# A change to a kernel

A Trainium2 kernel in Tile for eight cores. Each change is traced through the code before it is run; then its result is given, and at the end why.

## The inputs

From the reference program:

~~~python
kernel_name = 'mk_conv_attn_hybrid_d2_conv_nhwc512_r2_369eb1'
~~~

The reference program's inputs, by name, type and shape, before any split over the cores:

~~~text
x: bfloat16 [8, 32, 32, 256]
L0_conv_w_qkv: bfloat16 [256, 768]
L0_conv_q_gamma: bfloat16 [32]
L0_conv_q_beta: bfloat16 [32]
L0_conv_k_gamma: bfloat16 [32]
L0_conv_k_beta: bfloat16 [32]
L1_attn_w_qkv: bfloat16 [768, 256]
L1_attn_w_agg: bfloat16 [256, 256]
L1_attn_b_agg: bfloat16 [256]
L1_ffn_gate_weight: bfloat16 [1, 256, 8]
L1_ffn_experts: bfloat16 [8, 256, 256]
~~~

## The kernel

This version passes the check below.

~~~python
import contextlib
import ml_dtypes
import numpy as np
import concourse.bass as bass
from concourse import mybir
from concourse.libnrt import get_dma_mask_from_physical, logical_to_physical_core_id
from concourse.libnrt import PhysicalAddress
F32 = mybir.dt.float32
BF = mybir.dt.bfloat16
I32 = mybir.dt.int32
ALU = mybir.AluOpType
ACT = mybir.ActivationFunctionType
AX = mybir.AxisListType
def input_shard_spec():
    return {"x": (("core_a", "core_b", "hbm"), None, None, None)}
def ub(ap, axis, n):
    a = ap.unsqueeze(axis)
    shape = list(a.shape)
    shape[axis] = n
    return a.broadcast_to(shape)
def flat(ap):
    return ap.rearrange("p a b -> p (a b)")
def kernel(tc, ins, outs):
    nc = tc.nc
    bf = ml_dtypes.bfloat16
    x_in = ins["x"]
    out = outs[0]
    eye = np.eye(128, dtype=np.float32)
    cen = np.kron(np.eye(4), np.eye(32) - 1.0 / 32)
    hm = np.kron(np.eye(4), np.ones((32, 1)) / 32)
    g8 = np.kron(np.eye(16), np.ones((8, 8)) / 8)
    blk = np.kron(np.eye(4), np.ones((32, 32)) / 1024)
    eidx_np = np.tile(np.arange(1, 9, dtype=np.float32)[None, None, :], (128, 8, 1)).reshape(128, 64)
    pm = np.stack([(np.arange(128) // 32) % 2 == 0, (np.arange(128) // 32) % 2 == 1], axis=1)
    sel2 = np.zeros((128, 2))
    sel2[32, 0] = 1.0
    sel2[96, 1] = 1.0
    offb = np.full((128, 8), 1e30)
    for t in range(8):
        offb[8 * t : 8 * t + 8, t] = 0.0
    cb_np = np.concatenate([eye, cen, hm, sel2, np.kron(np.eye(4), np.ones((32, 32)) / 32), offb], axis=1).astype(bf)
    cf_np = np.concatenate([g8, blk, eidx_np, eye, pm], axis=1).astype(np.float32)
    NR, RC = 5, 15
    cand_np = np.zeros((NR, RC, 8), np.float32)
    edge_np = np.zeros((NR, RC, 8), np.float32)
    span = 1.0
    for i in range(NR):
        edges = [0.0]
        for j in range(1, RC + 1):
            v = span * j / (RC + 1)
            ex = np.floor(np.log2(v))
            c = np.round(v / 2.0 ** (ex - 6)) * 2.0 ** (ex - 6)
            ex = np.floor(np.log2(c))
            cand_np[i, j - 1, :] = c
            edge_np[i, j - 1, :] = c + 2.0 ** (ex - 8)
            edges.append(edge_np[i, j - 1, 0])
        edges.append(span)
        span = float(np.max(np.diff(edges)))
    cand_np = np.tile(cand_np.reshape(1, -1), (128, 1))
    edge_np = np.tile(edge_np.reshape(1, -1), (128, 1)).astype(np.float32)
    ident8_np = np.repeat(eye[:, :, None], 8, axis=2).reshape(128, 1024)
    cg_d = nc.inline_tensor(np.concatenate([cand_np, ident8_np], axis=1).astype(bf), "cg_tab")
    ed_d = nc.inline_tensor(edge_np, "ed_tab")
    cf_d = nc.inline_tensor(cf_np, "cf_tab")
    cb_d = nc.inline_tensor(cb_np, "cb_tab")
    with contextlib.ExitStack() as st:
        cp = st.enter_context(tc.tile_pool(name="cp", bufs=1))
        wk = st.enter_context(tc.tile_pool(name="wk", bufs=2))
        ep = st.enter_context(tc.tile_pool(name="ep", bufs=3))
        sgp = st.enter_context(tc.tile_pool(name="sgp", bufs=3))
        V, S, P, T = nc.vector, nc.scalar, nc.gpsimd, nc.tensor
        pid = nc.sync.partition_id()
        x_sb = cp.tile([128, 8, 256], BF, name="x_sb")
        xv = x_in.rearrange("b h w c -> (b h w c)").rearrange("(p t c) -> p t c", p=128, t=8)
        cb = cp.tile([128, 398], BF, name="cb")
        nc.sync.dma_start(out=x_sb[:, 0:4, :], in_=xv[:, 0:4, :])
        nc.scalar.dma_start(out=cb[:], in_=cb_d[:, :])
        nc.sync.dma_start(out=x_sb[:, 4:8, :], in_=xv[:, 4:8, :])
        S.preload_act_table_set("natural_log_exp_and_others")
        w0 = cp.tile([128, 2, 768], BF, name="w0")
        nc.sync.dma_start(out=w0[:], in_=ins["L0_conv_w_qkv"].rearrange("(k p) e -> p k e", p=128))
        cf = cp.tile([128, 450], F32, name="cf")
        nc.sync.dma_start(out=cf[:], in_=cf_d[:, :])
        ident = cb[:, 0:128]
        cenm = cb[:, 128:256]
        hmask = cb[:, 256:260]
        hblk = cb[:, 262:390]
        gavg = cf[:, 0:128]
        blkm = cf[:, 128:256]
        eidx = cf[:, 256:320]
        ident_f = cf[:, 320:448]
        sel2 = cb[:, 260:262]
        pmask = cf[:, 448:450]
        offb = cb[0:64, 390:398]
        gb4 = cp.tile([4, 4, 32], BF, name="gb4")
        for i, k in enumerate(["L0_conv_q_gamma", "L0_conv_q_beta", "L0_conv_k_gamma", "L0_conv_k_beta"]):
            nc.sync.dma_start(out=gb4[i : i + 1, 0, :], in_=ins[k].rearrange("(o p) -> o p", o=1))
        w1n = cp.tile([128, 6, 256], BF, name="w1n")
        wan = cp.tile([128, 2, 256], BF, name="wan")
        P.tensor_copy(out=w1n[0:1, 0, 0:2], in_=w0[0:1, 0, 0:2])
        P.tensor_copy(out=wan[0:1, 0, 0:2], in_=w0[0:1, 0, 0:2])
        nc.sync.dma_start(out=w1n[:], in_=ins["L1_attn_w_qkv"].rearrange("(b p) d -> p b d", p=128))
        nc.sync.dma_start(out=wan[:], in_=ins["L1_attn_w_agg"].rearrange("(b p) d -> p b d", p=128))
        bagg = cp.tile([128, 256], BF, name="bagg")
        nc.sync.dma_start(out=bagg[:], in_=ins["L1_attn_b_agg"][:].partition_broadcast(128))
        gw = cp.tile([128, 2, 8], BF, name="gw")
        nc.sync.dma_start(out=gw[:], in_=ins["L1_ffn_gate_weight"].rearrange("o (k p) e -> p (o k) e", p=128))
        wx = cp.tile([128, 2, 8, 256], BF, name="wx")
        for k in range(2):
            P.tensor_copy(out=wx[0:1, k, 0, 0:2], in_=wan[0:1, 0, 0:2])
            nc.sync.dma_start(out=wx[:, k, :, :], in_=ins["L1_ffn_experts"][:, 128 * k : 128 * k + 128, :].rearrange("e p o -> p e o"))
        cg = cp.tile([128, NR * RC * 8 + 1024], BF, name="cg")
        nc.sync.dma_start(out=cg[:], in_=cg_d[:, :])
        edge = cp.tile([128, NR * RC * 8], F32, name="edge")
        nc.sync.dma_start(out=edge[:], in_=ed_d[:, :])
        warm = cp.tile([128, 512], BF, name="warm")
        V.memset(warm[:], 0.0)
        e5 = cp.tile([128, 1], F32, name="e5")
        V.memset(e5[:], 1e-5)
        ones_bf = cp.tile([128, 128], BF, name="ones_bf")
        V.memset(ones_bf[:], 1.0)
        vaug = cp.tile([128, 8, 8, 64], BF, name="vaug")
        P.memset(vaug[:, :, :, 32:64], 1.0)
        x1b = cp.tile([128, 8, 256], F32, name="x1b")
        zt = [cp.tile([128, 2, 512], BF, name=f"zt{h}") for h in range(2)]
        w1t = cp.tile([128, 2, 768], BF, name="w1t")
        wat = cp.tile([128, 2, 256], BF, name="wat")
        qt = [[cp.tile([128, 512], BF, name=f"qt{g}{h}") for h in range(2)] for g in range(2)]
        kz = [[[cp.tile([128, 512], BF, name=f"kz{g}{par}{h}") for h in range(2)] for par in range(2)] for g in range(2)]
        def rstd(dst, var, scale=1.0):
            S.activation(out=dst, in_=var, func=ACT.Ln, bias=e5[:], scale=scale)
            S.activation(out=dst, in_=dst, func=ACT.Exp, scale=-0.5)
        lt = st.enter_context(tc.tile_pool(name="lt", bufs=1))
        ps = st.enter_context(tc.tile_pool(name="ps", bufs=2, space=bass.MemoryType.PSUM))
        po = st.enter_context(tc.tile_pool(name="po", bufs=2, space=bass.MemoryType.PSUM))
        pm = st.enter_context(tc.tile_pool(name="pm", bufs=2, space=bass.MemoryType.PSUM))
        def misc(shape, dt, name):
            return pm.tile(shape, dt, name=name, tag="m")
        if True:
            pre = lt
            turn = [0]
            def b1(shape, dt, name):
                turn[0] ^= 1
                if turn[0]:
                    return po.tile(shape, dt, name=name, tag="o")
                return misc(shape, dt, name)
            def b2(shape, dt, name):
                return ps.tile(shape, dt, name=name, tag="s")
            def gp_pad(alloc):
                pad = alloc([128, 512], F32, "pad")
                return pad[:]
            wps = b2([128, 2, 512], F32, "wps")
            def warmup(n, rhs=None, into=None):
                rhs = warm[:] if rhs is None else rhs
                into = wps[:, 0, :] if into is None else into
                for i in range(n):
                    T.matmul(into[:, 0 : rhs.shape[1]], lhsT=warm[:, 0:128], rhs=rhs, start=True, stop=True)
            man = tc.manual_schedule(engines={mybir.EngineType.PE})
            man.__enter__()
            warmup(8)
            xp = [[b1([128, 512], BF, f"xp{k}{h}") for h in range(2)] for k in range(2)]
            bst = cp.tile([128, 2, 6], F32, name="bst")
            gm0 = cp.tile([128, 2], F32, name="gm0")
            gm1 = cp.tile([128, 2, 2], F32, name="gm1")
            for h in range(2):
                for k in range(2):
                    for t in range(4 * h, 4 * h + 4):
                        T.transpose(out=xp[k][h][:, 128 * (t % 4) : 128 * (t % 4) + 128], in_=x_sb[:, t, 128 * k : 128 * k + 128], identity=ident)
                V.bn_stats(out=bst[:, h, :], in_=xp[0][h][:])
                junk = wk.tile([128, 512], BF, name="junk")
                S.activation(out=junk[:], in_=xp[1][h][:], func=ACT.Square, scale=1.0 / 32, accum_out=gm1[:, h, 1:2])
                junk2 = wk.tile([128, 512], BF, name="junk")
                S.activation(out=junk2[:], in_=xp[1][h][:], func=ACT.Copy, scale=1.0 / 1024, accum_out=gm1[:, h, 0:1])
            V.bn_aggr(out=gm0[:], in_=bst[:])
            V.scalar_tensor_tensor(out=gm0[:, 1:2], in0=gm0[:, 0:1], scalar=gm0[:, 0:1], in1=gm0[:, 1:2], op0=ALU.mult, op1=ALU.add)
            w0t = pre.tile([128, 4, 256], BF, name="w0t", tag="w0t")
            w0c = pre.tile([128, 2, 512], BF, name="w0c", tag="w0c")
            wtp_ = b2([128, 4, 256], BF, "wtp")
            wtp = wtp_[:]
            for b in range(4):
                for k in range(2):
                    T.transpose(out=wtp[:, b, 128 * k : 128 * k + 128], in_=w0[:, k, 128 * b : 128 * b + 128], identity=ident)
            V.tensor_copy(out=w0t[:, 0:2, :], in_=wtp[:, 0:2, :])
            V.tensor_copy(out=w0t[:, 2:4, :], in_=wtp[:, 2:4, :])
            warmup(2)
            wcp = b2([128, 2, 512], F32, "wcp")
            for k in range(2):
                for b in range(4):
                    T.matmul(wcp[:, k, 128 * b : 128 * b + 128], lhsT=w0t[:, b, 128 * k : 128 * k + 128], rhs=cenm, start=True, stop=True)
            gp_ = b2([128, 2, 2], F32, "gp")
            gp = gp_[:]
            T.matmul(gp[:, 0, :], lhsT=gavg, rhs=gm0[:], start=True, stop=True)
            for h in range(2):
                T.matmul(gp[:, 1, :], lhsT=gavg, rhs=gm1[:, h, :], start=h == 0, stop=h == 1)
            wp = b2([128, 2, 1024], BF, "wp")
            for k in range(2):
                for b in range(6):
                    T.transpose(out=wp[:, k, 128 * b : 128 * b + 128], in_=w1n[:, b, 128 * k : 128 * k + 128], identity=ident)
                for b in range(2):
                    T.transpose(out=wp[:, k, 768 + 128 * b : 896 + 128 * b], in_=wan[:, b, 128 * k : 128 * k + 128], identity=ident)
            gs = cp.tile([128, 2, 2], F32, name="gs")
            V.tensor_copy(out=gs[:], in_=gp)
            gvar = cp.tile([128, 2], F32, name="gvar")
            for k in range(2):
                V.scalar_tensor_tensor(out=gvar[:, k : k + 1], in0=gs[:, k, 0:1], scalar=gs[:, k, 0:1], in1=gs[:, k, 1:2], op0=ALU.mult, op1=ALU.subtract)
            V.tensor_scalar(out=gvar[:], in0=gvar[:], scalar1=-1.0, scalar2=0.0, op0=ALU.mult, op1=ALU.max)
            grs = cp.tile([128, 2], F32, name="grs")
            rstd(grs[:], gvar[:])
            gnb = cp.tile([128, 2], F32, name="gnb")
            V.scalar_tensor_tensor(out=gnb[:], in0=gs[:, :, 0], scalar=-1.0, in1=grs[:], op0=ALU.mult, op1=ALU.mult)
            S.activation(out=w0c[:, 0, :], in_=wcp[:, 0, :], func=ACT.Copy)
            S.activation(out=w0c[:, 1, :], in_=wcp[:, 1, :], func=ACT.Copy)
            xn = [[pre.tile([128, 512], BF, name=f"xn{k}{h}") for h in range(2)] for k in range(2)]
            for h in range(2):
                for k in range(2):
                    if (h, k) == (1, 0):
                        S.activation(out=xn[k][h][:], in_=xp[k][h][:], func=ACT.Identity, scale=grs[:, k : k + 1], bias=gnb[:, k : k + 1])
                    else:
                        V.tensor_scalar(out=xn[k][h][:], in0=xp[k][h][:], scalar1=grs[:, k : k + 1], scalar2=gnb[:, k : k + 1], op0=ALU.mult, op1=ALU.add)
            V.tensor_copy(out=w1t[:], in_=wp[:, :, 0:768])
            V.tensor_copy(out=wat[:], in_=wp[:, :, 768:1024])
            P.tensor_copy(out=gb4[:, 1:4, :], in_=ub(gb4[:, 0, :], 1, 3))
            gbp = b1([128, 4], F32, "gbp")
            T.matmul(gbp[:], lhsT=gb4[:].rearrange("p a b -> p (a b)"), rhs=ident[0:4, 0:4], start=True, stop=True)
            gbf = cp.tile([128, 4], F32, name="gbf")
            V.tensor_copy(out=gbf[:], in_=gbp[:])
            mgk = cp.tile([128, 128], F32, name="mgk")
            P.tensor_scalar(out=mgk[:], in0=blkm, scalar1=gbf[:, 2:3], scalar2=None, op0=ALU.mult)
            mbk = cp.tile([128, 128], F32, name="mbk")
            P.tensor_scalar(out=mbk[:], in0=blkm, scalar1=gbf[:, 3:4], scalar2=None, op0=ALU.mult)
            bqb = cp.tile([128, 128], BF, name="bqb")
            P.tensor_scalar(out=bqb[:], in0=ones_bf[:], scalar1=gbf[:, 1:2], scalar2=None, op0=ALU.mult)
            vv = pre.tile([128, 8, 256], BF, name="vv", tag="E1")
            kr = pre.tile([128, 8, 256], BF, name="kr", tag="E0")
            qc = pre.tile([128, 2, 1024], BF, name="qc", tag="E2")
            ks = pre.tile([128, 2, 1024], BF, name="ks", tag="K")
            def by_channel(c0, h):
                pp = b1([128, 512], F32, "qp")
                for k in range(2):
                    T.matmul(pp[:], lhsT=w0c[:, k, c0 : c0 + 128], rhs=xn[k][h][:], start=k == 0, stop=k == 1)
                return pp
            for h in range(2):
                for g in range(2):
                    pp = by_channel(256 + 128 * g, h)
                    S.activation(out=ks[:, g, 512 * h : 512 * h + 512], in_=pp[:], func=ACT.Square)
            def variances(dst, sq):
                vp_ = b1([128, 8, 8], F32, "vp_")
                for t in range(8):
                    for g in range(2):
                        T.matmul(vp_[:, t, 4 * g : 4 * g + 4], lhsT=sq[:, g, 128 * t : 128 * t + 128], rhs=hmask, start=True, stop=True)
                rstd(dst[:], vp_[:])
            def kv_half(h, c0, w):
                pp = b2([128, 4, 256], F32, "kvp")
                for j in range(4):
                    for k in range(2):
                        T.matmul(pp[:, j, :], lhsT=xn[k][h][:, 128 * j : 128 * j + 128], rhs=w[:, k, c0 : c0 + 256], start=k == 0, stop=k == 1)
                return pp
            def v_half(h):
                V.tensor_copy(out=vv[:, 4 * h : 4 * h + 4, :], in_=kv_half(h, 512, w0)[:])
            def k_half(h):
                pp = kv_half(h, 256, w0c)
                for tp in range(2):
                    sl = slice(4 * h + 2 * tp, 4 * h + 2 * tp + 2)
                    V.tensor_tensor(
                        out=kr[:, sl, :].rearrange("p t (h d) -> p t h d", d=32),
                        in0=pp[:, 2 * tp : 2 * tp + 2, :].rearrange("p t (h d) -> p t h d", d=32),
                        in1=ub(krs[:, sl, :], 3, 32),
                        op=ALU.mult,
                    )
            qpp = {}
            def q_a(g, h):
                pp = by_channel(128 * g, h)
                sq = wk.tile([128, 512], BF, name="sq")
                S.activation(out=sq[:], in_=pp[:], func=ACT.Square)
                qpp[g, h] = (pp, sq)
            def q_b(g, h):
                pp, sq = qpp[g, h]
                vb = b1([128, 512], F32, "vb")
                T.matmul(vb[:], lhsT=hblk, rhs=sq[:], start=True, stop=True)
                rq = wk.tile([128, 512], F32, name="rq")
                rstd(rq[:], vb[:])
                V.tensor_tensor(out=qc[:, g, 512 * h : 512 * h + 512], in0=pp[:], in1=rq[:], op=ALU.mult)
            krs = cp.tile([128, 8, 8], F32, name="krs")
            v_half(0)
            v_half(1)
            variances(krs, ks)
            q_a(0, 0)
            k_half(0)
            q_b(0, 0)
            q_a(1, 0)
            k_half(1)
            q_b(1, 0)
            q_a(0, 1)
            sv = b1([128, 256], F32, "sv")
            for t in range(8):
                T.matmul(sv[:], lhsT=ones_bf[:], rhs=vv[:, t, :], start=t == 0, stop=t == 7)
            svm = cp.tile([128, 2, 128], F32, name="svm")
            V.tensor_tensor(out=svm[:], in0=sv[:].rearrange("p (g e) -> p g e", g=2), in1=ub(mbk[:], 1, 2), op=ALU.mult)
            dp = b2([128, 2, 128], F32, "dp")
            for g in range(2):
                for t in range(8):
                    T.matmul(dp[:, g, :], lhsT=kr[:, t, 128 * g : 128 * g + 128], rhs=vv[:, t, 128 * g : 128 * g + 128], start=t == 0, stop=t == 7)
            bd = cp.tile([128, 2, 128], BF, name="bd")
            bdf = cp.tile([128, 2, 128], F32, name="bdf")
            V.tensor_tensor(out=bdf[:], in0=dp[:], in1=ub(mgk[:], 1, 2), op=ALU.mult)
            V.tensor_tensor(out=bd[:], in0=bdf[:], in1=svm[:], op=ALU.add)
            bdq = cp.tile([128, 2, 128], BF, name="bdq")
            V.tensor_scalar(out=bdq[:], in0=bd[:], scalar1=gbf[:, 0:1], scalar2=None, op0=ALU.mult)
            q_b(0, 1)
            q_a(1, 1)
            x1 = pre.tile([128, 8, 256], F32, name="x1", tag="X")
            z1 = pre.tile([128, 8, 256], BF, name="z1")
            st1 = cp.tile([128, 8, 6], F32, name="st1")
            mv1 = cp.tile([128, 8, 2], F32, name="mv1")
            rs1 = cp.tile([128, 8], F32, name="rs1")
            nm1 = cp.tile([128, 8], F32, name="nm1")
            oxs = {}
            def out_mm(t):
                if t % 2 == 0:
                    oxs[t // 2] = (b1 if t < 4 else b2)([128, 2, 256], F32, "ox")
                ox = oxs[t // 2][:, t % 2, :]
                for g in range(2):
                    gsl = slice(128 * g, 128 * g + 128)
                    T.matmul(ox[:, gsl], lhsT=ident, rhs=x_sb[:, t, gsl], start=True, stop=False)
                    T.matmul(ox[:, gsl], lhsT=bqb[:], rhs=bd[:, g, :], start=False, stop=False)
                    T.matmul(ox[:, gsl], lhsT=qc[:, g, 128 * t : 128 * t + 128], rhs=bdq[:, g, :], start=False, stop=True)
            def norm1(tp):
                sl = slice(2 * tp, 2 * tp + 2)
                ox = oxs[tp][:]
                for j in range(2):
                    V.bn_stats(out=st1[:, 2 * tp + j, :], in_=ox[:, j, :])
                for j in range(2):
                    V.bn_aggr(out=mv1[:, 2 * tp + j, :], in_=st1[:, 2 * tp + j, :])
                rstd(rs1[:, sl], mv1[:, sl, 1])
                for j in range(2):
                    t = 2 * tp + j
                    V.tensor_scalar(out=z1[:, t, :], in0=ox[:, j, :], scalar1=mv1[:, t, 0:1], scalar2=rs1[:, t : t + 1], op0=ALU.subtract, op1=ALU.mult)
                S.activation(out=x1[:, sl, :], in_=ox, func=ACT.Copy)
                P.tensor_tensor(out=x1b[:, sl, :], in0=x1[:, sl, :], in1=ub(bagg[:], 1, 2), op=ALU.add)
            def proj(b, h):
                pp = misc([128, 512], F32, "pp")
                for k in range(2):
                    T.matmul(pp[:], lhsT=w1t[:, k, 128 * b : 128 * b + 128], rhs=zt[h][:, k, :], start=k == 0, stop=k == 1)
                return pp
            def q_out(g, h, eng):
                pp = proj(g, h)
                if eng is S:
                    S.activation(out=qt[g][h][:], in_=pp[:], func=ACT.Copy)
                else:
                    V.tensor_copy(out=qt[g][h][:], in_=pp[:])
            def k_out(g, h, engs):
                pp = proj(2 + g, h)
                for par in range(2):
                    if engs[par] is S:
                        S.activation(out=kz[g][par][h][:], in_=pp[:], func=ACT.Copy, scale=pmask[:, par : par + 1])
                    else:
                        V.tensor_scalar(out=kz[g][par][h][:], in0=pp[:], scalar1=pmask[:, par : par + 1], scalar2=None, op0=ALU.mult)
            def v_step(tp):
                vp = misc([128, 2, 256], F32, "vp")
                for j in range(2):
                    t = 2 * tp + j
                    for k in range(2):
                        T.matmul(vp[:, j, :], lhsT=zt[t // 4][:, k, 128 * (t % 4) : 128 * (t % 4) + 128], rhs=w1t[:, k, 512:768], start=k == 0, stop=k == 1)
                V.tensor_copy(out=vaug[:, 2 * tp : 2 * tp + 2, :, 0:32], in_=vp[:].rearrange("p t (h d) -> p t h d", d=32))
            def turn1(h, eng):
                zp = misc([128, 2, 512], BF, "zp")
                for j in range(4):
                    for k in range(2):
                        T.transpose(out=zp[:, k, 128 * j : 128 * j + 128], in_=z1[:, 4 * h + j, 128 * k : 128 * k + 128], identity=ident)
                if eng is S:
                    S.activation(out=zt[h][:], in_=zp[:], func=ACT.Copy)
                else:
                    V.tensor_copy(out=zt[h][:], in_=zp[:])
            for t in range(4):
                out_mm(t)
            q_b(1, 1)
            norm1(0)
            norm1(1)
            for t in range(4, 8):
                out_mm(t)
            norm1(2)
            norm1(3)
            wq = po.tile([128, 512], F32, name="pad", tag="o")
            warmup(6, into=wq[:])
            turn1(0, S)
            warmup(3, into=wq[:])
            q_out(0, 0, S)
            k_out(0, 0, (S, V))
            turn1(1, V)
            v_step(0)
            k_out(0, 1, (S, V))
            v_step(1)
            man.__exit__(None, None, None)
        sat = [cp.tile([128, 2, 512], BF, name=f"sat{h}") for h in range(2)]
        x2 = lt.tile([128, 8, 256], F32, name="x2", tag="X")
        z2 = lt.tile([128, 8, 256], BF, name="z2", tag="K")
        st2 = cp.tile([128, 8, 6], F32, name="st2")
        mv2 = cp.tile([128, 8, 2], F32, name="mv2")
        rs2 = cp.tile([128, 8], F32, name="rs2")
        nm2 = cp.tile([128, 8], F32, name="nm2")
        z2t = [cp.tile([128, 2, 512], BF, name=f"z2t{h}") for h in range(2)]
        yy = lt.tile([128, 8, 8, 256], BF, name="yy")
        kk = cp.tile([128, 8, 8], F32, name="kk")
        kx = cp.tile([128, 8, 8, 8], BF, name="kx")
        xh = lt.tile([128, 4, 256], BF, name="xh", tag="w0t")
        xl = lt.tile([128, 4, 256], BF, name="xl", tag="w0c")
        P.tensor_copy(out=xh[:], in_=x1b[:, 4:8, :])
        P.tensor_tensor(out=xl[:], in0=x1b[:, 4:8, :], in1=xh[:], op=ALU.subtract)
        inv_s = float(1.0 / np.sqrt(32.0))
        def scores(qh, g, pr, kt):
            sp = ps.tile([128, 2, 512], F32, name="sp", tag="s")
            for j in range(2):
                r = 64 * j
                T.matmul(
                    sp[:, j, :],
                    lhsT=kz[g][pr][kt // 4][r : r + 64, 128 * (kt % 4) : 128 * (kt % 4) + 128],
                    rhs=qt[g][qh][r : r + 64, :],
                    start=True,
                    stop=True,
                    tile_position=(r, 0),
                )
            return sp
        steps = [(qh, g, pr, kt) for qh in range(2) for g in range(2) for pr in range(2) for kt in range(8)]
        hooks = [[] for _ in range(80)]
        def normalise(i):
            qh, g, pr, _ = steps[i]
            ov = ovs[qh, g, pr]
            sf = sgp.tile([128, 512], F32, name="sf")
            V.tensor_copy(out=sf[:], in_=ov[:])
            sg = wk.tile([128, 512], BF, name="sg")
            V.tensor_copy(out=sg[:], in_=sf[:])
            def sums():
                dn = misc([128, 4, 2], F32, "dn")
                for o in range(4):
                    T.matmul(dn[:, o, :], lhsT=sg[:, 128 * o : 128 * o + 128], rhs=sel2, start=True, stop=True)
                rc = wk.tile([128, 4, 2], F32, name="rc")
                V.reciprocal(out=rc[:], in_=dn[:])
                rx = wk.tile([128, 8, 64], BF, name="rx")
                V.tensor_copy(out=rx[:], in_=ub(flat(rc[:]), 2, 64))
                def spread():
                    rb = misc([128, 512], F32, "rb")
                    for o in range(4):
                        T.matmul(rb[:, 128 * o : 128 * o + 128], lhsT=flat(rx[:, 2 * o : 2 * o + 2, :]), rhs=ident, start=True, stop=True)
                    for j in range(2):
                        r = 32 * (pr + 2 * j)
                        V.tensor_tensor(out=sat[qh][r : r + 32, g, :], in0=rb[64 * j : 64 * j + 32, :], in1=sf[64 * j : 64 * j + 32, :], op=ALU.mult)
                hooks[i + 4].append(spread)
            hooks[i + 2].append(sums)
        ovs = {}
        def attention():
            sps = [scores(*steps[0]), scores(*steps[1])]
            for i in range(64):
                if i < 64:
                    qh, g, pr, kt = steps[i]
                    if kt == 0:
                        ov = po.tile([128, 512], F32, name="ov", tag="o")
                        ovs[qh, g, pr] = ov
                    ov = ovs[qh, g, pr]
                    e = ep.tile([128, 2, 512], BF, name="e")
                    S.activation(out=e[:], in_=sps.pop(0)[:], func=ACT.Exp, scale=inv_s)
                    if i + 2 < 64:
                        sps.append(scores(*steps[i + 2]))
                    for j in range(2):
                        h = 4 * g + pr + 2 * j
                        T.matmul(ov[64 * j : 64 * j + 64, :], lhsT=vaug[:, kt, h, :], rhs=e[:, j, :], start=kt == 0, stop=kt == 7, tile_position=(0, 64 * j))
                    if kt == 7 and i < 63:
                        normalise(i)
                for f in hooks[i]:
                    f()
        def agg(tp):
            ap_ = misc([128, 2, 256], F32, "ap_")
            t0 = 2 * tp
            for j in range(2):
                o = 128 * (2 * tp + j)
                for g in range(2):
                    T.matmul(ap_[:, j, :], lhsT=sat[0][:, g, o : o + 128], rhs=wat[:, g, :], start=g == 0, stop=g == 1)
            sl = slice(t0, t0 + 2)
            V.tensor_tensor(out=x2[:, sl, :], in0=ap_[:], in1=x1b[:, sl, :], op=ALU.add)
            for t in (t0, t0 + 1):
                V.bn_stats(out=st2[:, t, :], in_=x2[:, t, :])
            for t in (t0, t0 + 1):
                V.bn_aggr(out=mv2[:, t, :], in_=st2[:, t, :])
        def norm2(tp):
            t0 = 2 * tp
            sl = slice(t0, t0 + 2)
            rstd(rs2[:, sl], mv2[:, sl, 1])
            for t in (t0, t0 + 1):
                V.tensor_scalar(out=z2[:, t, :], in0=x2[:, t, :], scalar1=mv2[:, t, 0:1], scalar2=rs2[:, t : t + 1], op0=ALU.subtract, op1=ALU.mult)
        aps = []
        def residual(tp):
            ap_ = misc([128, 2, 256], F32, "ap_")
            aps.append(ap_)
            for i, part in enumerate((xh, xl)):
                T.matmul(flat(ap_[:]), lhsT=ident, rhs=flat(part[:, 2 * tp : 2 * tp + 2, :]), start=i == 0, stop=False)
        def tail():
            ov = ovs[1, 1, 1]
            sf = sgp.tile([128, 512], F32, name="sf")
            sg = wk.tile([128, 512], BF, name="sg")
            rx = wk.tile([128, 8, 64], BF, name="rx")
            half = [slice(256 * tp, 256 * tp + 256) for tp in range(2)]
            for q in half:
                V.tensor_copy(out=sf[:, q], in_=ov[:, q])
                V.tensor_copy(out=sg[:, q], in_=sf[:, q])
            busy(3)
            for tp in range(2):
                dn = small([128, 2, 2], F32, "dn")
                for o in range(2):
                    T.matmul(dn[:, o, :], lhsT=sg[:, 256 * tp + 128 * o : 256 * tp + 128 * o + 128], rhs=sel2, start=True, stop=True)
                rc = wk.tile([128, 2, 2], F32, name="rc")
                V.reciprocal(out=rc[:], in_=dn[:])
                V.tensor_copy(out=rx[:, 4 * tp : 4 * tp + 4, :], in_=ub(flat(rc[:]), 2, 64))
            busy(1)
            for tp in range(2):
                rb = small([128, 256], F32, "rb")
                for o in range(2):
                    i = 2 * (2 * tp + o)
                    T.matmul(rb[:, 128 * o : 128 * o + 128], lhsT=flat(rx[:, i : i + 2, :]), rhs=ident, start=True, stop=True)
                for j in range(2):
                    r = 32 * (1 + 2 * j)
                    V.tensor_tensor(out=sat[1][r : r + 32, 1, half[tp]], in0=rb[64 * j : 64 * j + 32, :], in1=sf[64 * j : 64 * j + 32, half[tp]], op=ALU.mult)
            for tp in range(2):
                for j in range(2):
                    o = 128 * (2 * tp + j)
                    T.matmul(aps[tp][:, j, :], lhsT=sat[1][:, 0, o : o + 128], rhs=wat[:, 0, :], start=False, stop=False)
            busy(1)
            for tp in range(2):
                for j in range(2):
                    o = 128 * (2 * tp + j)
                    T.matmul(aps[tp][:, j, :], lhsT=sat[1][:, 1, o : o + 128], rhs=wat[:, 1, :], start=False, stop=j == 1)
                busy(1 + 3 * tp)
                t0 = 4 + 2 * tp
                sl = slice(t0, t0 + 2)
                for j in range(2):
                    V.bn_stats(out=st2[:, t0 + j, :], in_=aps[tp][:, j, :])
                for j in range(2):
                    V.bn_aggr(out=mv2[:, t0 + j, :], in_=st2[:, t0 + j, :])
                rstd(rs2[:, sl], mv2[:, sl, 1])
                if tp == 0:
                    V.scalar_tensor_tensor(out=nm2[:, sl], in0=mv2[:, sl, 0], scalar=-1.0, in1=rs2[:, sl], op0=ALU.mult, op1=ALU.mult)
            fill(4)
            busy(4)
            for tp in range(2):
                t0 = 4 + 2 * tp
                for j in range(2):
                    t = t0 + j
                    if tp == 0:
                        S.activation(out=z2[:, t, :], in_=aps[tp][:, j, :], func=ACT.Identity, scale=rs2[:, t : t + 1], bias=nm2[:, t : t + 1])
                    else:
                        V.tensor_scalar(out=z2[:, t, :], in0=aps[tp][:, j, :], scalar1=mv2[:, t, 0:1], scalar2=rs2[:, t : t + 1], op0=ALU.subtract, op1=ALU.mult)
            for tp in range(2):
                zp = small([128, 2, 256], BF, "zp2")
                for j in range(2):
                    for k in range(2):
                        T.transpose(out=zp[:, k, 128 * j : 128 * j + 128], in_=z2[:, 4 + 2 * tp + j, 128 * k : 128 * k + 128], identity=ident)
                zq = z2t[1][:, :, 256 * tp : 256 * tp + 256]
                if tp == 0:
                    S.activation(out=zq, in_=zp[:], func=ACT.Copy)
                else:
                    V.tensor_copy(out=zq, in_=zp[:])
            for tp in range(2):
                S.activation(out=x2[:, 4 + 2 * tp : 6 + 2 * tp, :], in_=aps[tp][:], func=ACT.Copy)
            fill(2)
            logits(1, small)
            busy(3)
        def turn2(qh):
            zp2 = misc([128, 2, 512], BF, "zp2")
            for j in range(4):
                for k in range(2):
                    T.transpose(out=zp2[:, k, 128 * j : 128 * j + 128], in_=z2[:, 4 * qh + j, 128 * k : 128 * k + 128], identity=ident)
            V.tensor_copy(out=z2t[qh][:], in_=zp2[:])
        def logits(qh, alloc=misc):
            lp = alloc([128, 4, 8], F32, "lp")
            for j in range(4):
                for k in range(2):
                    T.matmul(lp[:, j, :], lhsT=z2t[qh][:, k, 128 * j : 128 * j + 128], rhs=gw[:, k, :], start=k == 0, stop=k == 1)
            sl = slice(4 * qh, 4 * qh + 4)
            V.tensor_scalar(out=kx[:, sl, :, :], in0=ub(lp[:], 2, 8), scalar1=1e-6, scalar2=None, op0=ALU.max)
            V.tensor_scalar(out=kk[:, sl, :], in0=lp[:], scalar1=1e-6, scalar2=None, op0=ALU.max)
        def expert(t, ee, eng, alloc):
            qh, j = t // 4, t % 4
            yp = alloc([128, 2, 512], F32, "yp") if alloc is wide else alloc([128, 1, 512], F32, "yp")
            if alloc is wide:
                last[0] = yp
            yp = yp[:, 0, :]
            def half(k):
                T.matmul(yp, lhsT=z2t[qh][:, k, 128 * j : 128 * j + 128], rhs=wx[:, k, 2 * ee : 2 * ee + 2, :].rearrange("p e o -> p (e o)"), start=k == 0, stop=k == 1)
                if k == 1:
                    ye = yy[:, t, 2 * ee : 2 * ee + 2, :].rearrange("p e o -> p (e o)")
                    if eng is V:
                        V.tensor_copy(out=ye, in_=yp)
                    else:
                        S.activation(out=ye, in_=yp, func=ACT.Copy)
            return half
        def small(shape, dt, name):
            return po.tile(shape, dt, name=name, tag="o")
        def wide(shape, dt, name):
            return ps.tile(shape, dt, name=name, tag="s")
        pend = []
        last = [None]
        def busy(n):
            if last[0] is None:
                last[0] = wide([128, 2, 512], F32, "yp")
            warmup(n, into=last[0][:, 1, :])
        def fill(n):
            for _ in range(n):
                if not pend and todo:
                    half = expert(*todo.pop(0), S, wide)
                    pend.extend([lambda: half(0), lambda: half(1)])
                if pend:
                    pend.pop(0)()
                else:
                    busy(1)
        hooks[0].append(lambda: v_step(2))
        hooks[1].append(lambda: v_step(3))
        hooks[8].append(lambda: k_out(1, 0, (V, V)))
        hooks[9].append(lambda: q_out(1, 0, V))
        hooks[11].append(lambda: k_out(1, 1, (V, V)))
        hooks[19].append(lambda: q_out(0, 1, V))
        hooks[22].append(lambda: q_out(1, 1, V))
        hooks[37].append(lambda: agg(0))
        hooks[38].append(lambda: agg(1))
        hooks[41].append(lambda: norm2(0))
        hooks[42].append(lambda: norm2(1))
        hooks[44].append(lambda: turn2(0))
        hooks[46].append(lambda: logits(0))
        hooks[61].append(lambda: residual(0))
        hooks[61].append(lambda: residual(1))
        todo = [(t, ee) for t in range(8) for ee in range(4)]
        for i in range(48, 60, 4):
            def both(te=todo.pop(0)):
                half = expert(*te, V, misc)
                half(0)
                half(1)
            hooks[i].append(both)
        with tc.manual_schedule(engines={mybir.EngineType.PE, mybir.EngineType.Activation}):
            attention()
            tail()
        with nc.allow_low_precision(reason="column and row factors meet bf16 gates in the sums"), tc.high_priority(offset=20000), tc.manual_schedule(engines={mybir.EngineType.PE, mybir.EngineType.Activation}):
            kb = cp.tile([128, 8, 8], BF, name="kb")
            V.tensor_copy(out=kb[:], in_=kk[:])
            kt_ps = small([64, 128], BF, "kt_ps")
            T.transpose(out=kt_ps[:], in_=kb[:].rearrange("p t e -> p (t e)"), identity=ident)
            ktt = cp.tile([64, 128], BF, name="ktt")
            V.tensor_copy(out=ktt[:], in_=kt_ps[:])
            r = None
            for it in range(8):
                cs = small([64, 8], F32, "cs")
                T.matmul(cs[:], lhsT=ident[0:64, 0:64], rhs=offb, start=True, stop=False)
                for t in range(8):
                    rhs = ones_bf[:, 0:8] if r is None else r[:, t : t + 1].broadcast_to([128, 8])
                    T.matmul(cs[:], lhsT=kx[:, t, :, :].rearrange("p a e -> p (a e)"), rhs=rhs, start=False, stop=t == 7)
                if it == 7:
                    cb_ps = small([128, 8], F32, "cb_ps")
                    for t in range(8):
                        T.matmul(cb_ps[:], lhsT=r[:, t : t + 1].broadcast_to([128, 128]), rhs=kb[:, t, :], start=t == 0, stop=t == 7)
                    cbr = cp.tile([128, 8], F32, name="cbr")
                    V.reciprocal(out=cbr[:], in_=cb_ps[:])
                    break
                cw = wk.tile([64, 8], BF, name="cw")
                V.reciprocal(out=cw[:], in_=cs[:])
                fill(2)
                rs_ps = small([128, 8], F32, "rs_ps")
                T.matmul(rs_ps[:], lhsT=ktt[:], rhs=cw[:], start=True, stop=True)
                fill(2)
                r = wk.tile([128, 8], BF, name="r")
                V.reciprocal(out=r[:], in_=rs_ps[:])
            V.tensor_tensor(out=kk[:], in0=kk[:], in1=ub(cbr[:], 1, 8), op=ALU.mult)
            rf = cp.tile([128, 8], F32, name="rf")
            V.tensor_reduce(out=rf[:], in_=kk[:], axis=AX.X, op=ALU.add)
            V.reciprocal(out=rf[:], in_=rf[:])
            V.tensor_tensor(out=kk[:], in0=kk[:], in1=ub(rf[:], 2, 8), op=ALU.mult)
            d = cp.tile([128, 8, 8], F32, name="d")
            dh = wk.tile([128, 8, 8], BF, name="dh")
            V.tensor_copy(out=dh[:], in_=kk[:])
            for i in range(NR):
                fill(6)
                cmp = wk.tile([128, 8, RC, 8], BF, name="cmp")
                V.tensor_tensor(
                    out=cmp[:],
                    in0=ub(dh[:], 2, RC),
                    in1=ub(cg[:, 8 * RC * i : 8 * RC * (i + 1)].rearrange("p (r e) -> p r e", e=8), 1, 8),
                    op=ALU.is_gt,
                )
                cn = small([128, 8 * RC], F32, "cn")
                for t in range(8):
                    T.matmul(cn[:], lhsT=ones_bf[:], rhs=cmp[:, t, :, :].rearrange("p r e -> p (r e)"), start=t == 0, stop=t == 7)
                ge = wk.tile([128, 8 * RC], F32, name="ge")
                V.scalar_tensor_tensor(out=ge[:], in0=cn[:], scalar=127.5, in1=edge[:, 8 * RC * i : 8 * RC * (i + 1)], op0=ALU.is_ge, op1=ALU.mult)
                m = wk.tile([128, 8], F32, name="m")
                V.tensor_reduce(out=m[:], in_=ge[:].rearrange("p (r e) -> p e r", e=8), axis=AX.X, op=ALU.max)
                src = kk if i == 0 else d
                if i < NR - 1:
                    dh = wk.tile([128, 8, 8], BF, name="dh")
                    V.tensor_tensor(out=dh[:], in0=src[:], in1=ub(m[:], 1, 8), op=ALU.subtract)
                V.tensor_tensor(out=d[:], in0=src[:], in1=ub(m[:], 1, 8), op=ALU.subtract)
            fill(len(pend) + 2 * len(todo) + 4)
            val = cp.tile([128, 8, 8], F32, name="val")
            V.scalar_tensor_tensor(out=val[:], in0=d[:], scalar=0.0, in1=eidx.rearrange("p (t e) -> p t e", e=8), op0=ALU.is_gt, op1=ALU.mult)
            sel = cp.tile([128, 8, 8], F32, name="sel")
            V.scalar_tensor_tensor(out=sel[:], in0=d[:], scalar=0.0, in1=kk[:], op0=ALU.is_gt, op1=ALU.mult)
            mx = cp.tile([128, 8], F32, name="mx")
            V.tensor_reduce(out=mx[:], in_=val[:], axis=AX.X, op=ALU.max)
            V.tensor_tensor(out=val[:], in0=val[:], in1=ub(mx[:], 2, 8), op=ALU.is_equal)
            gg = cp.tile([128, 8, 8], BF, name="gg")
            V.tensor_tensor(out=gg[:], in0=sel[:], in1=val[:], op=ALU.mult)
        NP = 8
        TP = 8 // NP
        fin = [cp.tile([128, TP * 256], BF, name=f"fin{i}") for i in range(NP)]
        every = [lt.tile([128, 8, TP * 256], BF, name=f"every{i}", tag=f"E{i % 8}") for i in range(NP)]
        for i in range(NP):
            P.memset(every[i][:], 0.0)
        ov_ = out.rearrange("b h w c -> (b h w c)").rearrange("(r p f) -> p r f", r=8, p=128)
        ident8 = cg[:, NR * RC * 8 :].rearrange("p (c e) -> p c e", e=8)
        for t in range(8):
            dg = wk.tile([128, 128, 8], BF, name="dg")
            V.tensor_tensor(out=dg[:], in0=ident8, in1=ub(gg[:, t, :], 1, 128), op=ALU.mult)
            fp = po.tile([128, 256], F32, name="fp", tag="o")
            for e in range(8):
                T.matmul(fp[:], lhsT=dg[:, :, e], rhs=yy[:, t, e, :], start=e == 0, stop=e == 7)
            i, o = t // TP, 256 * (t % TP)
            V.tensor_tensor(out=fin[i][:, o : o + 256], in0=fp[:], in1=x2[:, t, :], op=ALU.add)
        with tc.collective(replica_groups=[list(range(8))], shared_outs=[e_[:] for e_ in every], sems=NP) as cc:
            for arm in tc.SwitchCoreId([mybir.EngineType.Pool], n=128):
                rank = arm.logical % 8
                base = arm.logical - rank
                me = int(arm)
                dst = logical_to_physical_core_id(base, arm.node_id_4)
                dpa = PhysicalAddress.from_phys(dst, node_id=arm.node_id_4)
                if rank:
                    mask = get_dma_mask_from_physical(me % 128, dst)
                    for i in range(NP):
                        cc.remote_dma(every[i][:, rank, :], fin[i][:], remote_sem=cc.sems[i], pid=dpa.pnc, routing_id=dpa.rid, dma_engine_mask=mask)
                else:
                    cc.wait_entry_barrier(synchronizes=[])
                    tot = 0
                    for r in range(1, 8):
                        src = logical_to_physical_core_id(base + r, arm.node_id_4)
                        tot += bin(get_dma_mask_from_physical(src, dst)).count("1")
                    for i in range(NP):
                        cc.wait_inc(cc.sems[i], tot, acquire=[every[i][:]])
        w = TP * 256
        for i in range(NP):
            nc.scalar.dma_start(out=ov_[:, 0, w * i : w * i + w], in_=fin[i][:])
        with tc.If(pid == 0):
            for i in range(NP):
                nc.sync.dma_start(out=ov_[:, 1:8, w * i : w * i + w], in_=every[i][:, 1:8, :])
~~~

## The check

Each version is built for the chip and then run in the instruction-level simulator with its race detector on. The run must end, and the outputs must be finite and agree with the reference within bounds. A version can fail by a data race, a semaphore race, a deadlock, NaN or inf, wrong values, a read of memory that it has not written, or a refusal by the build. The simulator fills memory that was never written with NaN and refuses most reads of bytes that still belong to an earlier tile. Tile gives a tile its slot at its first write; tiles of one tag take their slots in the order in which the code first writes them, while other ready work may be reordered; a deadlock over slots is found when the kernel is built. The race detector takes semaphore waits and drains, with what follows from them, as order. Queue order serves between TensorE's matmuls and transposes, except in the row-tile case below; on another engine it does not order a compute instruction's write after an earlier compute instruction's read, whatever the distance. It also counts as data races, when nothing orders them, two engines on one PSUM bank and 32-partition quadrant, reads included; two matmuls from different row tiles of one tiling mode into one bank and quadrant; and two Pool instructions in which different Q7 cores both read or both write the same 16 partitions, the cores being counted from each operand's start partition. A wait on an engine's compute instruction covers its earlier compute instructions. Most reads of SBUF or PSUM bytes last written under another tensor's name are refused, padding included.

## Change 1, to the kernel above

~~~diff
--- before.py
+++ after.py
@@ -422,9 +422,7 @@
             return sp
         steps = [(qh, g, pr, kt) for qh in range(2) for g in range(2) for pr in range(2) for kt in range(8)]
         hooks = [[] for _ in range(80)]
-        def normalise(i):
-            qh, g, pr, _ = steps[i]
-            ov = ovs[qh, g, pr]
+        def normalise(qh, g, pr, ov, later=lambda n, f: f()):
             sf = sgp.tile([128, 512], F32, name="sf")
             V.tensor_copy(out=sf[:], in_=ov[:])
             sg = wk.tile([128, 512], BF, name="sg")
@@ -444,8 +442,8 @@
                     for j in range(2):
                         r = 32 * (pr + 2 * j)
                         V.tensor_tensor(out=sat[qh][r : r + 32, g, :], in0=rb[64 * j : 64 * j + 32, :], in1=sf[64 * j : 64 * j + 32, :], op=ALU.mult)
-                hooks[i + 4].append(spread)
-            hooks[i + 2].append(sums)
+                later(4, spread)
+            later(2, sums)
         ovs = {}
         def attention():
             sps = [scores(*steps[0]), scores(*steps[1])]
@@ -464,7 +462,7 @@
                         h = 4 * g + pr + 2 * j
                         T.matmul(ov[64 * j : 64 * j + 64, :], lhsT=vaug[:, kt, h, :], rhs=e[:, j, :], start=kt == 0, stop=kt == 7, tile_position=(0, 64 * j))
                     if kt == 7 and i < 63:
-                        normalise(i)
+                        normalise(qh, g, pr, ov, lambda n, f: hooks[i + n].append(f))
                 for f in hooks[i]:
                     f()
         def agg(tp):
@@ -498,10 +496,12 @@
             sg = wk.tile([128, 512], BF, name="sg")
             rx = wk.tile([128, 8, 64], BF, name="rx")
             half = [slice(256 * tp, 256 * tp + 256) for tp in range(2)]
+            for tp in range(2):
+                residual(tp)
             for q in half:
                 V.tensor_copy(out=sf[:, q], in_=ov[:, q])
                 V.tensor_copy(out=sg[:, q], in_=sf[:, q])
-            busy(3)
+            busy(1)
             for tp in range(2):
                 dn = small([128, 2, 2], F32, "dn")
                 for o in range(2):
@@ -623,17 +623,90 @@
         hooks[42].append(lambda: norm2(1))
         hooks[44].append(lambda: turn2(0))
         hooks[46].append(lambda: logits(0))
-        hooks[61].append(lambda: residual(0))
-        hooks[61].append(lambda: residual(1))
+        early = []
         todo = [(t, ee) for t in range(8) for ee in range(4)]
         for i in range(48, 60, 4):
             def both(te=todo.pop(0)):
+                early.append(te)
                 half = expert(*te, V, misc)
                 half(0)
                 half(1)
             hooks[i].append(both)
+        LIMIT = 74.0
+        flag_v = {}
+        peak = cp.tile([128, 2], F32, name="peak")
+        head_rows = hblk.rearrange("p (m s) -> p m s", s=4)[:, :, 0]
+        def squares(which):
+            tiles = [[kz[g][par][h] for par in range(2)] for g in range(2) for h in range(2)] if which else [[qt[g][h]] for g in range(2) for h in range(2)]
+            nn = misc([128, 512], F32, "nn")
+            for i, group in enumerate(tiles):
+                for n, t_ in enumerate(group):
+                    sq_ = wk.tile([128, 512], BF, name="junk")
+                    P.tensor_tensor(out=sq_[:], in0=t_[:], in1=t_[:], op=ALU.mult)
+                    T.matmul(nn[32 * i : 32 * i + 32, :], lhsT=head_rows, rhs=sq_[:], start=n == 0, stop=n == len(group) - 1, tile_position=(0, 32 * i))
+            V.tensor_reduce(out=peak[:, which : which + 1], in_=nn[:], axis=AX.X, op=ALU.max)
+        def flag():
+            pt = misc([1, 2, 128], F32, "pt")
+            for i in range(2):
+                T.matmul(pt[:, i, :], lhsT=peak[:, i : i + 1], rhs=ident_f, start=True, stop=True)
+            pk = cp.tile([1, 2], F32, name="pk")
+            V.tensor_reduce(out=pk[:], in_=pt[:], axis=AX.X, op=ALU.max)
+            fl = cp.tile([1, 1], I32, name="fl")
+            V.tensor_scalar(out=fl[:], in0=pk[:, 0:1], scalar1=pk[:, 1:2], scalar2=LIMIT * LIMIT / 32.0, op0=ALU.mult, op1=ALU.is_gt)
+            flag_v["t"] = fl
+        def load_flag():
+            flag_v["v"] = nc.values_load(flag_v["t"][0:1, 0:1], min_val=0, max_val=1)
+        def guarded():
+            for qh in range(2):
+                for g in range(2):
+                    for pr in range(2):
+                        ended = (qh, g, pr) == (1, 1, 1)
+                        ov = ovs[1, 1, 1] if ended else po.tile([128, 512], F32, name="ov", tag="o")
+                        for o in range(4):
+                            for j in range(2):
+                                r = 64 * j
+                                sp = ps.tile([128, 2, 512], F32, name="sp", tag="s")
+                                for kh in range(2):
+                                    T.matmul(sp[:, kh, :], lhsT=qt[g][qh][r : r + 64, 128 * o : 128 * o + 128], rhs=kz[g][pr][kh][r : r + 64, :], start=True, stop=True, tile_position=(r, 0))
+                                top = wk.tile([128, 1], F32, name="top")
+                                V.tensor_reduce(out=top[:], in_=flat(sp[:]), axis=AX.X, op=ALU.max)
+                                V.tensor_scalar(out=top[:], in0=top[:], scalar1=-inv_s, scalar2=None, op0=ALU.mult)
+                                e = ep.tile([128, 2, 512], BF, name="e")
+                                S.activation(out=e[:], in_=sp[:], func=ACT.Exp, scale=inv_s, bias=top[:])
+                                et_ps = misc([128, 8, 128], BF, "et_ps")
+                                for kt in range(8):
+                                    T.transpose(out=et_ps[:, kt, :], in_=e[:, kt // 4, 128 * (kt % 4) : 128 * (kt % 4) + 128], identity=ident)
+                                et = ep.tile([128, 2, 512], BF, name="e")
+                                V.tensor_copy(out=flat(et[:]), in_=flat(et_ps[:]))
+                                for kt in range(8):
+                                    T.matmul(
+                                        ov[r : r + 64, 128 * o : 128 * o + 128],
+                                        lhsT=vaug[:, kt, 4 * g + pr + 2 * j, :],
+                                        rhs=et[:, kt // 4, 128 * (kt % 4) : 128 * (kt % 4) + 128],
+                                        start=kt == 0,
+                                        stop=kt == 7,
+                                        tile_position=(0, r),
+                                    )
+                        if not ended:
+                            normalise(qh, g, pr, ov)
+            for tp in range(2):
+                agg(tp)
+                norm2(tp)
+            turn2(0)
+            logits(0)
+            for te in early:
+                half = expert(*te, V, misc)
+                half(0)
+                half(1)
+        hooks[26].append(lambda: squares(1))
+        hooks[29].append(lambda: squares(0))
+        hooks[32].append(flag)
+        hooks[50].append(load_flag)
         with tc.manual_schedule(engines={mybir.EngineType.PE, mybir.EngineType.Activation}):
             attention()
+        with tc.If(flag_v["v"]):
+            guarded()
+        with tc.manual_schedule(engines={mybir.EngineType.PE, mybir.EngineType.Activation}):
             tail()
         with nc.allow_low_precision(reason="column and row factors meet bf16 gates in the sums"), tc.high_priority(offset=20000), tc.manual_schedule(engines={mybir.EngineType.PE, mybir.EngineType.Activation}):
             kb = cp.tile([128, 8, 8], BF, name="kb")
~~~

### Trace

1. Hunks in the diff's order.
 - `normalise` now takes `(qh, g, pr, ov, later=...)`, and its two hook appends become `later(4, spread)` (inside `sums`) and `later(2, sums)`. Tiles touched: `sf`, `sg`, `dn`, `rc`, `rx`, `rb`, `sat`.
 - `attention` passes `lambda n, f: hooks[i + n].append(f)`.
 - `tail` calls `residual(0)` and `residual(1)` at its start (tag "m"), and `busy(3)` becomes `busy(1)`. The two hook-61 entries go.
 - `early` records the three `both` pairs.
 - New: `peak`, `head_rows`, `squares`, `flag`, `load_flag`, `guarded`, and hooks 26, 29, 32 and 50. They use tags "m", "s", "o", "e" and "junk", with small tiles `pk`, `fl` and `top`.
 - `tc.If(flag_v["v"])` stands between attention and the tail, which becomes two manual schedules.

2. `normalise`, first call. At i = 7, `normalise(0, 0, 0, ov, lambda ...)` reaches `later(2, sums)` at once, so `sums` lands in hooks[9], as before. `later(4, spread)` stands inside `sums`, which runs when attention's loop is at 9. Which `i` does the lambda see then? The lambda is written in `attention`, and its `i` is the loop variable of `for i in range(64)`, looked up when the lambda is called. At that call i = 9, so `spread` goes to hooks[13]. Before the change, `i` was the parameter of `normalise`, fixed at 7, and `spread` went to hooks[11]. Every spread is therefore two steps later: base + 6, not base + 4.

3. Does the shift matter? The calls come at i = 7, 15, 23, 31, 39, 47, 55. Sums run at 9, 17, 25, 33, 41, 49, 57. Spreads now run at 13, 21, 29, 37, 45, 53, 61. All are below 64, so none is lost. For `sf`, three slots and one allocation per eight steps leave room, and `rx` has two slots on the same cadence. No slot trouble follows from the delay.

4. The consumers of `sat[0]` come next. `hooks[37].append(lambda: agg(0))` and `hooks[38].append(lambda: agg(1))` are placed before attention runs. `steps[31]` is (qh 0, g 1, pr 1, kt 7). Its spread writes `sat[0][r : r + 32, 1, :]` for r = 32 and 96. That spread is now appended to hooks[37] at i = 33, behind the entry already there. At i = 37, `for f in hooks[i]` runs agg(0) first and the spread second.

5. What does agg(0) read? `T.matmul(ap_[:, j, :], lhsT=sat[0][:, g, o : o + 128], ...)` for j = 0, 1 and g = 0, 1 takes all 128 partitions and columns 0 to 255. For g = 1, rows 0..31 and 64..95 were written by the pr = 0 spread, whose base is 23 and which now runs at 29. Rows 32..63 and 96..127 have no earlier writer: the only writers of `sat[0]` are these spreads. `sat` comes from `cp` with one slot per name, so there is no previous round of data. In the traced program the read precedes the write, so Tile takes the later spread as a write after a read and holds it behind agg(0). Dependency tracking cannot swap them. With PE in manual schedule, agg's matmuls also precede rb's on that queue. This is a read of 64 unwritten partitions on every schedule. agg(1), at 38, comes after the spread and is sound.

6. Can `guarded` rescue it? It reruns agg only if the flag is set, and after attention; the bad read at hook 37 has already happened. The finding stands on either branch.

7. `squares`. kz(1,1) is written at hook 11 and qt(1,1) at 22, so hooks 26 and 29 read written tiles. Group i writes `nn[32 * i : 32 * i + 32, :]` at `tile_position=(0, 32 * i)`, with K = 128 and M = 32 (128 / 4 columns). These are four column tiles in separate quadrants with no differing row tiles, which the Trainium skill's PSUM page allows in one bank. `start` on n = 0 clears bits only in that group's quadrant. Pool reads SBUF and writes SBUF, which is legal.

8. `flag`. `pt` is [1, 2, 128] fp32, and `peak` and `ident_f` are both fp32. The two groups have disjoint columns and each ends in one matmul, so the second `start` clears bits whose data is already complete. The threshold agrees: each peak is a squared norm over 32, and the product against LIMIT²/32 matches scores scaled by 1/√32. `fl` is written at hook 32 and loaded at 50.

9. `guarded` slots. `ovs[1, 1, 1]` holds one "o" slot through the tail, and seven other `ov` tiles rotate in the other, each freed by the `sf` copy. `sp` alternates the two "s" slots, so row tiles 0 and 64 fall in different banks. `et_ps` is 8 × 128 × 2 = 2048 bytes, one bank. The default `later` runs sums and spread immediately. `residual` now follows the If, so neither "m" slot is held across it. No cycle shows. How `values_load` and `tc.If` take a bare value lies in lines not printed.

10. `residual` in the tail: its `start` matmul precedes the `start=False` ones of `aps[tp]`, and `xh` and `xl` are long written. `busy(1)` only removes dummy work. This place is sound.

11. Weighing. The certain fault is the late-bound `i`: the spread of step 31 moves from hook 35 to hook 37, behind agg(0), whose matmuls then read half of `sat[0][:, 1, 0:256]` before any write. The forecast is a failure as a read of never-written memory. If reported by its consequence, it would be NaN in `x2`. A build refusal over the conditional is only possible, not shown.

Verdict before the run: it reads memory that it has not written, or goes out of bounds (chance of passing: 4 in 100).

### Result

The version read memory that it had not written, or went out of bounds.

~~~text
concourse.bass_interp.WorkerFailure: Worker process crashed during simulation: 1 (exit code 1), 2 (exit code 1), 3 (exit code 1), 4 (exit code 1), 5 (exit code 1), 6 (exit code 1), 7 (exit code 1), 8 (exit code 1)
Worker 1 raised RuntimeError: Attempt to read data for sbuf tensor sat0_619 (id: 82) accessed memory that's partially uninitialized
(The other workers' errors are in this exception's `raised`, and on stderr.)
~~~

## Trying a fix

Steps 2, 4 and 5 already found this: `sat0_619` is `sat[0]`, partially uninitialized because `lambda n, f: hooks[i + n].append(f)` reads `i` at call time, putting the last `spread` for it in hooks[37] behind `agg(0)`. The repair has to fix `i` when the lambda is made.

~~~diff
--- before.py
+++ after.py
@@ -463,5 +463,5 @@
                         T.matmul(ov[64 * j : 64 * j + 64, :], lhsT=vaug[:, kt, h, :], rhs=e[:, j, :], start=kt == 0, stop=kt == 7, tile_position=(0, 64 * j))
                     if kt == 7 and i < 63:
-                        normalise(qh, g, pr, ov, lambda n, f: hooks[i + n].append(f))
+                        normalise(qh, g, pr, ov, lambda n, f, i=i: hooks[i + n].append(f))
                 for f in hooks[i]:
                     f()
~~~

With `i=i` the step-31 call puts `sums` in hooks[33] and `spread` in hooks[35], two steps before `agg(0)`, so all 128 partitions of `sat[0]` are written. The call passes two arguments, so the default is kept. What the first fault may have hidden is later in the change: the flag load inside the manual schedule, and the PE row tiles of `guarded` under `tc.If`. Those remain the main risk. Chance of passing: 72 in 100.

The patched version passed the check.

The pass confirms that `i=i` cures the fault: `spread` is filed at the base plus 4 again, so the last one for `sat[0]` is traced at 35. It adds no wait and gives up no part of the change. A parameter of `normalise` that carries the base step would serve as well. The run does not show whether `guarded` was taken, tests no other hunk alone, and the patched version was not run on a chip.

## Why change 1 failed

The rule that decides the case comes from Python's closures: a lambda looks up an enclosing function's loop variable when it is called, not when it is made. Before the change, `i` was `normalise`'s own parameter. Each call had its own value, which `sums` still saw when it ran two steps later.

A chip would be harmed: the matmuls would contract over leftover SBUF bytes, and `x2` would keep the wrong sums wherever the guarded branch is not taken (not run).

The trace in hindsight. Steps 2, 4 and 5 decided it, and they hold against the code and the runs. Step 9's "through the tail" is too long: the last reads of `ovs[1, 1, 1]` are the copies into `sf` near the tail's start, after which its slot is free.

Step 9 left the builder's handling of `values_load` and `tc.If` to unprinted lines. The patched version contains both and passed, so that doubt about the build is settled. Its pass does not show whether the guarded branch was taken. Step 11's alternative, NaN in `x2`, was not what the check reported. The passing run showed no second fault behind the first.

To carry over. When a lambda or inner function reads a variable of an enclosing function and is called later, work out the variable's value at the call. Where that value decides when work is traced, compare the new place, including the place within a hook's list, with the first reader of the data.
